# A change to a kernel

A Trainium2 kernel in raw Bass. Each change is traced through the code before it is run; then its result is given, and at the end why.

## The inputs

The reference program's inputs, by name, type and shape:

~~~text
L0_attn_a_x: float32 [8, 256, 128]
L0_attn_a_w_qkv: float32 [3072, 128]
L0_attn_a_w_out: float32 [128, 1024]
L0_attn_a_rel_bias: float32 [255, 16]
L0_attn_b_w_kv_down: float32 [128, 128]
L0_attn_b_w_kv_up: float32 [128, 2048]
L0_attn_b_w_q: float32 [128, 1024]
L0_attn_b_w_out: float32 [1024, 128]
L0_ffn_Wr: float32 [128, 8]
L0_ffn_br: float32 [8]
L0_ffn_ln_g: float32 [128]
L0_ffn_ln_b: float32 [128]
L0_ffn_W1: float32 [8, 128, 512]
L0_ffn_b1: float32 [8, 512]
L0_ffn_W2: float32 [8, 512, 128]
L0_ffn_b2: float32 [8, 128]
~~~

## The kernel

This version passes the check below. Parts that the changes do not touch are left out, as marked.

~~~python
from contextlib import ExitStack
import numpy as np
import concourse.bass as bass
from concourse import mybir
# ... lines 5 to 10 stand in the diff
NT = 16
NB = 8
# ... lines 13 to 18 stand in the diff
class Counter:
    def __init__(self, handle, step=1):
        self.handle, self.step, self.n = handle, step, 0
    def up(self, ins):
        ins.then_inc(self.handle, self.step)
        self.n += self.step
        return self, self.n
class Waits:
    def __init__(self):
        self.seen = {}
    def __call__(self, eng, *marks):
        for m in marks:
# ... lines 31 to 33 left out
            key = (eng.engine, c)
            if self.seen.get(key, 0) < v:
                eng.wait_ge(c.handle, v)
                self.seen[key] = v
def build(nc, t):
    pe, dve, act, pool, sp = nc.tensor, nc.vector, nc.scalar, nc.gpsimd, nc.sync
    ctx = ExitStack()
    names = [0]
    def sem(name, step=1):
        return Counter(ctx.enter_context(nc.semaphore(name)), step)
    wait = Waits()
    c_pe, c_dve, c_act, c_pool = sem("c_pe"), sem("c_dve"), sem("c_act"), sem("c_pool")
    def sb(name, shape, dt=F32, scope=None):
        return (scope or ctx).enter_context(nc.sbuf_tensor(name, shape, dt))
# ... lines 48 to 65 stand in the diff
    b1s = sb("b1s", [128, 512], F32R)
# ... lines 67 to 73 stand in the diff
    ident = sb("ident", [128, 128])
    tri = sb("tri", [128, 128])
    ones = sb("ones", [128, 128])
    lng, lnb = sb("lng", [128, 128]), sb("lnb", [128, 128])
    brb = sb("brb", [128, NE])
    wr = sb("wr", [128, NE])
    half = sb("half", [128, 16])
    stats = sb("stats", [128, 2, 6])
# ... lines 82 to 88 stand in the diff
    iota_s = sb("iota_s", [128, NS])
    cT = sb("cT", [128, 16])
    base = ExitStack()
    a_ring = [sb(f"ring{i}", [128, 2, 2, 256], scope=base) for i in range(3)]
    a_pt = [sb(f"pt{i}", [128, 2, 512], scope=base) for i in range(2)]
    a_th = [sb(f"th{i}", [128, 512], F32R, scope=base) for i in range(2)]
    a_tl = [sb(f"tl{i}", [128, 512], F32R, scope=base) for i in range(2)]
    a_v = [sb(f"v{i}", [128, 2, 1024], scope=base) for i in range(2)]
    a_oh = sb("oh", [128, 8, 256], F32R, scope=base)
    a_ol = sb("ol", [128, 8, 256], F32R, scope=base)
    a_xh = sb("xh", [128, 2, 128], scope=base)
    a_ph = sb("ph", [128, 2, 128], scope=base)
    a_pT = sb("pT", [128, 256], scope=base)
    a_xth = [sb(f"xth{i}", [128, 256], F32R, scope=base) for i in range(2)]
    a_xtl = [sb(f"xtl{i}", [128, 256], F32R, scope=base) for i in range(2)]
    a_mn = [sb(f"mn{i}", [128, 4], scope=base) for i in range(3)]
    a_sm = [sb(f"sm{i}", [128, 4], scope=base) for i in range(3)]
    a_rs = [sb(f"rs{i}", [128, 4], scope=base) for i in range(3)]
    s2 = sb("s2", [128, 2, 6], scope=base)
    m2 = sb("m2", [128, 2, 2], scope=base)
    r2 = sb("r2", [128, 2], scope=base)
    b_only = ExitStack()
    a_lth = [sb(f"lth{i}", [128, 256], F32R, scope=b_only) for i in range(2)]
# ... lines 112 to 118 stand in the diff
    wqn = sb("wqn", [128, 8, 128], scope=pre)
    wkn = sb("wkn", [128, 8, 128], scope=pre)
    wvn = sb("wvn", [128, 8, 128], scope=pre)
# ... lines 122 to 140 stand in the diff
    bq = sb("bq", [128, 1024], scope=fs)
    bu = sb("bu", [128, 2048], scope=fs)
    bqT = sb("bqT", [128, 8, 128], scope=fs)
    bkT = sb("bkT", [128, 8, 128], scope=fs)
    bkd = sb("bkd", [128, 128], scope=fs)
    bo = sb("bo", [128, 8, 128], scope=fs)
    fs.close()
    xv = t["x"].rearrange("b (s p) d -> p (b s) d", p=128)
    ov = t["out"].rearrange("b (s p) d -> p (b s) d", p=128)
    d_x = load(x[:, :, :], xv)
    wq3 = t["w_qkv"].rearrange("(d c h) x -> c d h x", c=3, h=16)
    c_w = dma_sem()
    for j, w in enumerate((wqn, wkn, wvn)):
        for hh in range(2):
            d_w = load(w[64 * hh:64 * hh + 64, :, :], wq3[j, :, hh::2, :], c=c_w, eng=act if hh else sp)
    d_won = load(won[:, :], t["w_out_a"])
    d_T = load(a_T[:, 0:16, :], t["bias"], eng=act)
    d_wr = load(wr[:, :], t["Wr"])
    c_b = dma_sem()
    load(lng[:, :], t["ln_g"].rearrange("(a d) -> a d", a=1).broadcast_to((128, 128)), c=c_b)
    load(lnb[:, :], t["ln_b"].rearrange("(a d) -> a d", a=1).broadcast_to((128, 128)), c=c_b)
    d_b = load(brb[:, :], t["br"].rearrange("(a d) -> a d", a=1).broadcast_to((128, NE)), c=c_b)
    def setup(ins):
        k = c_pool.up(ins)
        wait(pool, k)
        return k
    setup(pool.memset(ident[:, :], 0.0))
    k_id = setup(pool.affine_select(out=ident[:, :], in_=ident[:, :], compare_op=ALU.not_equal, fill=1.0,
                                    base=0, pattern=[[-1, 128]], channel_multiplier=1))
    k_h = setup(pool.memset(half[:, :], -0.5))
# ... lines 171 to 177 stand in the diff
    for row in (0, 32):
        setup(pool.iota(pidi[row:row + NE, :], pattern=[[0, 1]], base=0, channel_multiplier=1))
        k_pid = setup(pool.tensor_copy(pid[row:row + NE, :], pidi[row:row + NE, :]))
    setup(pool.iota(iota_i[:, :], pattern=[[1, 32]], base=0, channel_multiplier=0))
# ... lines 182 to 193 stand in the diff
        if he is act:
            i = act.activation(high, src, ACT.Copy, scale=1.0 if scale is None else scale)
        else:
            i = he.tensor_copy(high, src)
        a = cnt[id(he)].up(i)
        wait(le, a, *after)
        if scale is None:
            i = le.tensor_tensor(low, src, high.bitcast(F32), ALU.subtract)
        else:
            i = le.scalar_tensor_tensor(low, src, scale, high.bitcast(F32), ALU.mult, ALU.subtract)
        return a, cnt[id(le)].up(i)
    def three(out, ah, al, bh, bl, first=True, last=True):
        pe.matmul(out, ah, bh, start=first, stop=False)
        pe.matmul(out, al, bh, start=False, stop=False)
        return pe.matmul(out, ah, bl, start=False, stop=last)
    def tr(out, src):
        return pe.transpose(out, src, ident[:, :])
    def products(q, k, banks):
        marks = []
        for g in range(2):
            for hh in range(2):
                bank = banks[2 * g + hh]
                rows = slice(64 * hh, 64 * hh + 64)
                for j in range(4):
                    i = pe.matmul(bank[:, 128 * j:128 * j + 128], q[rows, 4 * g + j, :], k[rows, 4 * g + j, :],
                                  start=True, stop=True)
                m = c_pe.up(i)
                v = [w[:, :].rearrange("p (c h n) -> p h c n", h=2, n=128)[:, hh, 4 * g:4 * g + 4, :] for w in (mh, ml)]
                marks += split(*v, bank[:, :].rearrange("p (c n) -> p c n", c=4), [m], scale=-0.125)
        return marks
    free = [None] * 8
    wait(pe, d_w, k_id)
    k_m = []
    k_m += products(wqn, wkn, ps[0:4])
    for g in range(2):
        bank = ps[4 + g]
        for j in range(4):
            i = tr(bank[:, 128 * j:128 * j + 128], wvn[:, 4 * g + j, :])
        k = c_pe.up(i)
        r = slice(512 * g, 512 * g + 512)
        k_m += split(wvh[:, r], wvl[:, r], bank[:, :], [k])
    wait(pe, d_won)
    for g in range(2):
        bank = ps[6 + g]
        for j in range(4):
            i = tr(bank[:, 128 * j:128 * j + 128], won[:, 512 * g + 128 * j:512 * g + 128 * j + 128])
        k = c_pe.up(i)
        w = wo[:, 4 * g:4 * g + 4, :]
        k_m += split(w[:, :, 0:128], w[:, :, 128:256], bank[:, :].rearrange("p (c n) -> p c n", c=4), [k])
    wait(pool, d_T, k_T0)
    tc = a_T[:, 0:16, 255:256]
    wait(dve, d_T)
    k = c_dve.up(dve.tensor_copy(cT[:, :], tc.rearrange("p a b -> p (a b)")))
    wait(dve, k)
    k_T = c_dve.up(dve.tensor_tensor(a_T[:, 0:16, :], cT[:, :].rearrange("p (a b) -> p a b", b=1).broadcast_to((128, 16, 256)),
                                     a_T[:, 0:16, :], ALU.subtract))
    k_weights = k_m + [k_T, k_T0]
    stage_free = [None, None]
    chunks = []
    for e in range(NE):
        r = slice(512 * e, 512 * e + 512)
        chunks.append((w1h[:, r], w1l[:, r], t["W1"][e]))
        w = w2[:, 4 * e:4 * e + 4, :]
        chunks.append((w[:, :, 0:128], w[:, :, 128:256], t["W2"][e].rearrange("(c p) d -> p c d", p=128)))
    c_st = [dma_sem(), dma_sem()]
    k_ff = [None]
    def stage_chunk(n):
        if n >= len(chunks):
            return
        h, l, src = chunks[n]
        s = stage[n % 2]
        dst = s[:, :] if len(src.shape) == 2 else s[:, :].rearrange("p (c d) -> p c d", c=4)
        d = load(dst, src, after=[stage_free[n % 2]], c=c_st[n % 2])
        _, stage_free[n % 2] = split(h, l, dst, [d], he=pool, le=pool)
        k_ff[0] = stage_free[n % 2]
    def stage_bias(src, dst, w):
        s, c = stage[0], c_st[0]
        for row in (0, 32):
            d = load(s[row:row + NE, 0:w], src, after=[stage_free[0]], c=c)
        wait(pool, d, (c_pool, c_pool.n))
        setup(pool.tensor_copy(dst[0:NE, :], s[0:NE, 0:w]))
        setup(pool.tensor_copy(dst[32:32 + NE, :], s[32:32 + NE, 0:w]))
        stage_free[0] = setup(pool.tensor_tensor(dst[32:32 + NE, :], s[32:32 + NE, 0:w],
                                                     dst[32:32 + NE, :].bitcast(F32), ALU.subtract))
        k_ff[0] = stage_free[0]
    def norm_a(src, st, m, r, after):
        wait(dve, *after)
        for j in range(2):
            k = c_dve.up(dve.bn_stats(st[:, j, :], src[:, j, :]))
        wait(dve, k)
        for j in range(2):
            k = c_dve.up(dve.bn_aggr(m[:, j, :], st[:, j, :]))
        wait(dve, k)
        k = c_dve.up(dve.tensor_scalar(r[:, :], m[:, :, 1], EPS, None, ALU.add))
        wait(pool, k, k_h)
        return c_pool.up(pool.tensor_tensor(r[:, :], r[:, :], half[:, 0:2], ALU.pow))
    def norm_b(dst, src, m, r, k, *after):
        wait(dve, k, *after)
        for j in range(2):
            k = c_dve.up(dve.tensor_scalar(dst[:, j, :], src[:, j, :], m[:, j, 0:1], r[:, j:j + 1],
                                           ALU.subtract, ALU.mult))
        return k
    def gain(dst, k):
        wait(pool, k, d_b)
        bc = lambda a: a[:, :].rearrange("p (a d) -> p a d", a=1).broadcast_to((128, 2, 128))
        k = c_pool.up(pool.tensor_tensor(dst, dst, bc(lng), ALU.mult))
        wait(pool, k)
        return c_pool.up(pool.tensor_tensor(dst, dst, bc(lnb), ALU.add))
    def attention(stage_b, x_ready, w_ready, table, table_ready, extra):
# ... lines 303 to 309 stand in the diff
        def pre_a(b):
            k_r1[b] = norm_a(x[:, 2 * b:2 * b + 2, :], stats, mv, rstd, [x_ready(b), k_x.get(b - 1)])
# ... lines 312 to 344 stand in the diff
            for hh in range(2):
                h = 2 * c + hh
                r = slice(128 * h, 128 * h + 128)
                i = three(PT_[:, 256 * hh:256 * hh + 256], mh[:, r], ml[:, r], a_xth[b % 2][:, :], a_xtl[b % 2][:, :])
            k = k_T_[u] = c_pe.up(i)
            k_tH[u], k_tL[u] = split(a_th[u % 2][:, :], a_tl[u % 2][:, :], PT_[:, :], [k, k_S.get(u - 2)])
        def S(u):
            b, c = divmod(u, 8)
            H, L, marks = key(b)
            wait(pe, k_tH[u], k_tL[u], *marks[b])
# ... lines 355 to 362 stand in the diff
                    i = three(bank[:, 256 * it:256 * it + w], a_th[u % 2][:, q], a_tl[u % 2][:, q],
                              H[b % 2][:, 0:w], L[b % 2][:, 0:w])
                k = c_pe.up(i)
                wait(dve, k, k_TR.get(2 * (u - 3) + hh), table_ready)
                for it in range(2):
                    w = 128 if causal and it == 0 else 256
                    k2 = c_dve.up(dve.tensor_tensor_reduce(
                        ring[:, hh, it, 0:w], bank[:, 256 * it:256 * it + w], table(2 * c + hh, it), 1.0, BIG,
                        ALU.add, ALU.min, mn[:, 2 * hh + it:2 * hh + it + 1]))
                k_mn[n] = k2
                wait(act, k2, k_nrm.get(u - 3))
                for it in range(2):
                    w = 128 if causal and it == 0 else 256
                    q = slice(2 * hh + it, 2 * hh + it + 1)
                    k3 = c_act.up(act.activation(ring[:, hh, it, 0:w], ring[:, hh, it, 0:w], ACT.Exp,
                                                 bias=mn[:, q], scale=-1.0, accum_out=sm[:, q]))
            k_S[u] = k
            k_exp[u] = k3
        def weigh(u):
            ring, sm, rs = a_ring[u % 3], a_sm[u % 3], a_rs[u % 3]
            k3 = k_exp[u]
            wait(dve, k3)
            k4 = c_dve.up(dve.reciprocal(rs[:, :], sm[:, :]))
            wait(pool, k4, k3)
            for hh in range(2):
                for it in range(2):
                    w = 128 if causal and it == 0 else 256
                    q = slice(2 * hh + it, 2 * hh + it + 1)
                    k5 = c_pool.up(pool.tensor_scalar(ring[:, hh, it, 0:w], ring[:, hh, it, 0:w], rs[:, q], 1.0,
                                                      ALU.mult, ALU.mult))
            k_nrm[u] = k5
        def TR(u):
            ring = a_ring[u % 3]
            wait(pe, k_nrm[u])
            for hh in range(2):
                n = 2 * u + hh
                bank = PP[hh]
                wait(pe, k_PT.get(n - 2))
                for jt in range(2):
                    for it in range(2):
                        if causal and jt > it:
                            continue
                        i = tr(bank[:, 256 * jt + 128 * it:256 * jt + 128 * it + 128],
                               ring[:, hh, it, 128 * jt:128 * jt + 128])
                k = k_TR[n] = c_pe.up(i)
                eng, cnt = (dve, c_dve) if hh else (act, c_act)
                wait(eng, k, k_PV.get(u - 2))
                cp = dve.tensor_copy if hh else act.copy
                if causal:
                    cp(a_pt[u % 2][:, hh, 0:256], bank[:, 0:256])
                    k_PT[n] = cnt.up(cp(a_pt[u % 2][:, hh, 384:512], bank[:, 384:512]))
                else:
                    k_PT[n] = cnt.up(cp(a_pt[u % 2][:, hh, :], bank[:, :]))
        def PV(u):
            b, c = divmod(u, 8)
            wait(pe, k_PT[2 * u], k_PT[2 * u + 1], V[(b, 3)], k_O.get(u - 1))
            for jt in range(2):
                lo = 128 if causal and jt == 1 else 0
                for hh in range(2):
                    i = pe.matmul(PO[64 * hh:64 * hh + 64, lo:256],
                                  a_v[b % 2][:, jt, 128 * c + 64 * hh:128 * c + 64 * hh + 64],
                                  a_pt[u % 2][:, hh, 256 * jt + lo:256 * jt + 256], start=(jt == 0), stop=(jt == 1))
# ... lines 425 to 431 stand in the diff
                    pe.matmul(PX[:, 256 * j:256 * j + 256], a_oh[:, c, r], wo[:, c, :], start=(c == 0), stop=False)
                    i = pe.matmul(PX[:, 256 * j:256 * j + 128], a_ol[:, c, r], wo[:, c, 0:128],
                                  start=False, stop=(c == 7))
            k = k_out[b] = c_pe.up(i)
            xx = x[:, 2 * b:2 * b + 2, :]
# ... lines 437 to 475 stand in the diff
        pre_a(0)
        pre_a2(0)
# ... lines 478 to 484 stand in the diff
                    values(*divmod(s, 8))
            if 2 <= s <= n_u + 1:
                weigh(s - 2)
            if 1 <= s <= n_u:
                S(s - 1)
            for lag, what in ((-6, pre_a), (-5, pre_a2), (-3, pre_b), (-2, pre_c if stage_b else None)):
                b = at(s, lag)
                if b and what:
                    what(b)
            if 3 <= s < n_u + 3:
                TR(s - 3)
            if (b := at(s, 12)) is not None:
# ... lines 497 to 544 stand in the diff
        a, o = f_e[1], [f_e[2], f_e[3], f_e[4]]
        for n, d in enumerate((1, 2, 4)):
# ... lines 547 to 577 stand in the diff
        wait(pe, k_ei)
# ... lines 579 to 587 stand in the diff
                           [k, k_hm.get(4 * (g - 2) + 3)])
        def H(s):
            g, j = divmod(s, 4)
            bank = ps[2 + s % 2]
            wait(pe, *k_x[g], k_h.get(s - 2), k_ff[0], k_sel)
            r = slice(128 * j, 128 * j + 128)
            e = pe.value_load(f_ei[0:1, s:s + 1], min_val=0, max_val=NE - 1)
            wh, wl = w1h[:, bass.ds(e * 512, 512)], w1l[:, bass.ds(e * 512, 512)]
            three(bank[:, :], f_xth[g % 2][:, r], f_xtl[g % 2][:, r], wh, wl, last=False)
            i = pe.matmul(bank[:, :], f_sel[:, s:s + 1].broadcast_to((128, 128)), b1s[:, :], start=False, stop=True)
            k = k_hm[s] = c_pe.up(i)
            wait(act, k, k_th.get(s - 2))
            k_h[s] = c_act.up(act.activation(f_h[s % 2][:, :], bank[:, :], ACT.Relu))
        def HT(s):
            bank = ps[4 + s % 2]
            wait(pe, k_h[s], k_ht.get(s - 2, (None, None))[1])
            for f in range(4):
                i = tr(bank[:, 128 * f:128 * f + 128], f_h[s % 2][:, 128 * f:128 * f + 128])
            k = k_th[s] = c_pe.up(i)
            k_ht[s] = split(f_hth[s % 2][:, :], f_htl[s % 2][:, :], bank[:, :], [k, k_ym.get(s - 2)])
        def Y(s):
            bank = ps[6 + s % 2]
            wait(pe, *k_ht[s], k_y.get(s - 2))
            e = pe.value_load(f_ei[0:1, s:s + 1], min_val=0, max_val=NE - 1)
            o = bank[:, 0:128]
            for f in range(4):
                r = slice(128 * f, 128 * f + 128)
                pe.matmul(bank[:, 0:256], f_hth[s % 2][:, r],
                          w2[:, bass.ds(e * 4 + f, 1), :].rearrange("p a n -> p (a n)"), start=(f == 0), stop=False)
                pe.matmul(o, f_htl[s % 2][:, r],
                          w2[:, bass.ds(e * 4 + f, 1), 0:128].rearrange("p a n -> p (a n)"), start=False, stop=False)
            i = pe.matmul(o, f_sel[:, s:s + 1].broadcast_to((128, 128)), b2s[:, :], start=False, stop=True)
            k = k_ym[s] = c_pe.up(i)
# ... lines 621 to 631 stand in the diff
            if 1 <= s <= NS:
# ... lines 633 to 651 stand in the diff
        return marks
    def all_done():
        return [(c, c.n) for c in (c_pe, c_dve, c_act, c_pool) if c.n]
    def barrier():
        m = all_done()
# ... lines 657 to 677 stand in the diff
    d_bd = load(bkd[:, :], t["w_kv_down"])
    d_bo = load(bo[:, :, :], t["w_out_b"].rearrange("(c p) n -> p c n", p=128))
    k_wb = []
    def weights_b():
        n = 0
        for src, dst, d in ((bq, bqT, d_bq), (bu, bkT, d_bu)):
            for g in range(2):
                bank = ps[2 + n]
                n += 1
                wait(pe, d)
                for j in range(4):
                    i = tr(bank[:, 128 * j:128 * j + 128], src[:, 512 * g + 128 * j:512 * g + 128 * j + 128])
                k = c_pe.up(i)
                wait(act, k)
                k = c_act.up(act.copy(dst[:, 4 * g:4 * g + 4, :], bank[:, :].rearrange("p (a b) -> p a b", a=4)))
        wait(pe, k)
        k_wb.extend(products(bqT, bkT, ps[2:6]))
        k_wb.extend(split(wvh[:, :], wvl[:, :], bu[:, 1024:2048], [d_bu]))
# ... lines 696 to 709 stand in the diff
    last = []
# ... lines 711 to 717 stand in the diff
        "L0_attn_b_w_q", "L0_attn_b_w_out", "L0_ffn_Wr", "L0_ffn_br", "L0_ffn_ln_g", "L0_ffn_ln_b",
        "L0_ffn_W1", "L0_ffn_b1", "L0_ffn_W2", "L0_ffn_b2"]
_SHORT = {"L0_attn_a_x": "x", "L0_attn_a_w_qkv": "w_qkv", "L0_attn_a_w_out": "w_out_a",
          "L0_attn_b_w_kv_down": "w_kv_down", "L0_attn_b_w_kv_up": "w_kv_up", "L0_attn_b_w_q": "w_q",
          "L0_attn_b_w_out": "w_out_b", "L0_ffn_Wr": "Wr", "L0_ffn_br": "br", "L0_ffn_ln_g": "ln_g",
          "L0_ffn_ln_b": "ln_b", "L0_ffn_W1": "W1", "L0_ffn_b1": "b1", "L0_ffn_W2": "W2", "L0_ffn_b2": "b2"}
def kernel(**inputs):
    import concourse.bacc as bacc
    from concourse.bass_utils import run_bass_kernel_spmd
    nc = bacc.Bacc("TRN2", target_bir_lowering=False, num_devices=1)
    arrays, t = {}, {}
    def give(name, a):
        arrays[f"in_{name}"] = a
        t[name] = nc.dram_tensor(f"in_{name}", a.shape, mybir.dt.from_np(a.dtype), kind="ExternalInput").ap()
# ... lines 732 to 737 left out
    t["out"] = nc.dram_tensor("out_0", (8, 256, 128), F32, kind="ExternalOutput").ap()
# ... lines 739 to 741 left out
~~~

## The check

Each version is built for the chip and then run in the instruction-level simulator with its race detector on. The run must end, and the outputs must be finite and agree with the reference within bounds. A version can fail by a data race, a semaphore race, a deadlock, NaN or inf, wrong values, a read of memory that it has not written, or a refusal by the build. The simulator fills memory that was never written with NaN and refuses most reads of bytes that still belong to an earlier tile.

## Change 1, to the kernel above

~~~diff
--- before.py
+++ after.py
@@ -5,6 +5,7 @@
 F32 = mybir.dt.float32
 F32R = mybir.dt.float32r
 I32 = mybir.dt.int32
+U32 = mybir.dt.uint32
 ALU = mybir.AluOpType
 ACT = mybir.ActivationFunctionType
 AX = mybir.AxisListType.X
@@ -13,6 +14,9 @@
 NC = 8
 NE = 8
 NS = 23
+REG = 2048 + 128
+XROWS = NE * REG + 7 * 128
+NOWHERE = 1 << 20
 EPS = 1e-5
 BIG = 3.0e38
 MASKED = 1.0e30
@@ -48,18 +52,28 @@
     def dma_sem():
         names[0] += 1
         return sem(f"d{names[0]}", 16)
+    class Spare:
+        def __init__(self):
+            self.free, self.n = {3: None, 7: None}, 3
+        def take(self):
+            self.n = 10 - self.n
+            wait(pe, self.free[self.n])
+            return ps[self.n], self.n
+    spare = Spare()
     def load(dst, src, eng=None, after=(), c=None):
         eng = eng or sp
         wait(eng, *after)
         c = c or dma_sem()
         return c.up(eng.dma_start(dst, src))
     ps = [ctx.enter_context(nc.psum_tensor(f"ps{i}", [128, 512], F32)) for i in range(8)]
-    PT_, PX = ps[0], ps[7]
-    PS = ps[1:4]
+    PT_ = ps[0]
+    PS = ps[1:3]
     PP = ps[4:6]
     PO = ps[6]
-    xs_dram = nc.dram_tensor("xs_scratch", (NS * 128, 128), F32).ap()
-    ys_dram = nc.dram_tensor("ys_scratch", (NS * 128, 128), F32).ap()
+    xs_dram = nc.dram_tensor("xs_scratch", (XROWS, 129), F32).ap()
+    ys_dram = nc.dram_tensor("ys_scratch", (NT * 128, 128), F32).ap()
+    c_sc, c_ys, c_pad = dma_sem(), dma_sem(), dma_sem()
+    d_row = [None]
     x = sb("x", [128, NT, 128])
     w1h, w1l = sb("w1h", [128, NE * 512], F32R), sb("w1l", [128, NE * 512], F32R)
     w2 = sb("w2", [128, NE * 4, 256], F32R)
@@ -67,7 +81,14 @@
     b2s = sb("b2s", [128, 128], F32R)
     pid = sb("pid", [128, 1])
     pidi = sb("pidi", [128, 1], I32)
-    xn = sb("xn", [128, NT, 128])
+    xn = sb("xn", [128, NT, 129])
+    gate = sb("gate", [128, NT])
+    posi = sb("posi", [128, NT], I32)
+    posf = sb("posf", [128, 2])
+    run, runi = sb("run", [128, NE]), sb("runi", [128, NE], I32)
+    bas, hot = sb("bas", [128, 2, NE]), sb("hot", [128, 2, NE])
+    gsub, gexp, gmx = sb("gsub", [128, 2, NE]), sb("gexp", [128, 2, NE]), sb("gmx", [128, 2])
+    padt = sb("padt", [128, 129])
     mh, ml = sb("mh", [128, 16 * 128], F32R), sb("ml", [128, 16 * 128], F32R)
     wvh, wvl = sb("wvh", [128, 1024], F32R), sb("wvl", [128, 1024], F32R)
     wo = sb("wo", [128, 8, 256], F32R)
@@ -82,7 +103,7 @@
     mv = sb("mv", [128, 2, 2])
     rstd = sb("rstd", [128, 2])
     kdh, kdl = sb("kdh", [128, 128], F32R), sb("kdl", [128, 128], F32R)
-    lg = sb("lg", [128, NT, NE])
+    lg = sb("lg", [128, 2, NE])
     iota_i = sb("iota_i", [128, 32], I32)
     iota_e = sb("iota_e", [128, NE])
     iota_k = sb("iota_k", [128, 16])
@@ -112,7 +133,8 @@
     a_ltl = [sb(f"ltl{i}", [128, 256], F32R, scope=b_only) for i in range(2)]
     b_cm = sb("cm", [128, 256], scope=b_only)
     b_only.close()
-    a_T = sb("T", [128, 17, 256], scope=base)
+    a_TA = sb("T", [128, 16 * 256 + 128], scope=base)
+    a_T = a_TA[:, 0:4096].rearrange("p (h n) -> p h n", h=16)
     stage = [sb(f"stage{i}", [128, 512], scope=base) for i in range(2)]
     base.close()
     pre = ExitStack()
@@ -122,19 +144,17 @@
     won = sb("won", [128, 1024], scope=pre)
     pre.close()
     fs = ExitStack()
-    f_xs = sb("f_xs", [128, NS, 128], scope=fs)
+    f_xs = sb("f_xs", [128, NS, 129], scope=fs)
     f_ys = sb("f_ys", [128, NS, 128], scope=fs)
     f_xth = [sb(f"f_xth{i}", [128, 512], F32R, scope=fs) for i in range(2)]
     f_xtl = [sb(f"f_xtl{i}", [128, 512], F32R, scope=fs) for i in range(2)]
     f_h = [sb(f"f_h{i}", [128, 512], scope=fs) for i in range(2)]
     f_hth = [sb(f"f_hth{i}", [128, 512], F32R, scope=fs) for i in range(2)]
     f_htl = [sb(f"f_htl{i}", [128, 512], F32R, scope=fs) for i in range(2)]
-    f_oh = [sb(f"f_oh{i}", [128, NT, NE], scope=fs) for i in range(8)]
-    f_s = [sb(f"f_s{i}", [128, NT], scope=fs) for i in range(6)]
     f_e = [sb(f"f_e{i}", [128, NE], scope=fs) for i in range(6)]
-    f_g = sb("f_g", [128, NS, NE], scope=fs)
+    f_g, f_g2 = sb("f_g", [128, NS, NE], scope=fs), sb("f_g2", [128, NS, NE], scope=fs)
     f_k16 = sb("f_k16", [128, NE, 16], scope=fs)
-    f_i = sb("f_i", [128, NT], I32, scope=fs)
+    f_row, f_ri = sb("f_row", [128, NS], scope=fs), sb("f_ri", [128, NS], I32, scope=fs)
     f_ei = sb("f_ei", [128, NS], I32, scope=fs)
     f_ef = sb("f_ef", [128, NS], scope=fs)
     f_sel = sb("f_sel", [128, NS], F32R, scope=fs)
@@ -171,7 +191,7 @@
     setup(pool.memset(ones[:, :], 1.0))
     k_tri = setup(pool.affine_select(out=tri[:, :], in_=ones[:, :], compare_op=ALU.is_gt, fill=0.0,
                                      base=0, pattern=[[1, 128]], channel_multiplier=-1))
-    k_T0 = setup(pool.memset(a_T[:, 16, :], 0.0))
+    k_T0 = setup(pool.memset(a_TA[:, 4096:4224], 0.0))
     setup(pool.memset(b1s[:, :].bitcast(F32), 0.0))
     k_b0 = setup(pool.memset(b2s[:, :].bitcast(F32), 0.0))
     setup(pool.memset(pid[:, :], -1.0))
@@ -182,12 +202,12 @@
     setup(pool.tensor_copy(iota_s[:, :], iota_i[:, 0:NS]))
     setup(pool.tensor_scalar(iota_k[:, :], iota_i[:, 0:16], 128.0, 0.0, ALU.mult, ALU.add))
     k_iota = setup(pool.tensor_scalar(iota_e[:, :], iota_i[:, 0:NE], -1.0, float(NE), ALU.mult, ALU.add))
-    c_z = dma_sem()
-    d_zero = [None]
-    def fill_zero(s):
-        if 0 <= s < NS:
-            wait(sp, k_T0)
-            d_zero[0] = c_z.up(sp.dma_start(xs_dram[128 * s:128 * s + 128, :], a_T[:, 16, 0:128]))
+    setup(pool.memset(padt[:, 0:128], 0.0))
+    k_padt = setup(pool.memset(padt[:, 128:129].bitcast(I32), NOWHERE))
+    k_tok = setup(pool.iota(xn[:, :, 128:129].bitcast(I32).rearrange("p t a -> p (t a)"), pattern=[[128, NT]], base=0,
+                            channel_multiplier=1))
+    d_empty = load(xs_dram[NE * REG:XROWS, :].rearrange("(k p) d -> p k d", p=128),
+                   padt[:, :].rearrange("p (k d) -> p k d", k=1).broadcast_to((128, 7, 129)), after=[k_padt])
     def split(high, low, src, after, scale=None, he=act, le=dve):
         wait(he, *after)
         cnt = {id(act): c_act, id(dve): c_dve, id(pool): c_pool}
@@ -303,7 +323,7 @@
         causal = stage_b
         xT, lT, V = {}, {}, {}
         k_T_, k_tH, k_tL, k_S, k_mn, k_exp, k_nrm, k_TR, k_PT, k_PV, k_O, k_OH = ({} for _ in range(12))
-        k_out, k_xh_free, k_psx, k_post = {}, [None], [None], {}
+        k_out, k_xh_free, k_post = {}, [None], {}
         k_x = {}
         last_T = {}
         k_r1 = {}
@@ -312,33 +332,37 @@
         def pre_a2(b):
             k_x[b] = norm_b(a_xh, x[:, 2 * b:2 * b + 2, :], mv, rstd, k_r1[b], k_xh_free[0])
         def pre_b(b):
-            wait(pe, k_x[b], k_psx[0], k_id)
+            PX, n = spare.take()
+            wait(pe, k_x[b], k_id)
             for j in range(2):
                 i = tr(PX[:, 128 * j:128 * j + 128], a_xh[:, j, :])
             k = c_pe.up(i)
             k_xh_free[0] = k
-            gone = [k_S.get(8 * (b - 2) + 7), k_V.get((b - 2, 3))] if not stage_b else [k_lat.get(b - 2), k_T_.get(8 * (b - 2) + 7)]
+            gone = ([k_lat.get(b - 2), k_T_.get(8 * (b - 2) + 7)] if stage_b
+                    else [k_S.get(8 * (b - 2) + 7), k_V.get((b - 2, 3))])
             xT[b] = split(a_xth[b % 2][:, :], a_xtl[b % 2][:, :], PX[:, 0:256], [k, *gone])
-            k_psx[0] = xT[b][1]
+            spare.free[n] = xT[b][1]
         k_lat = {}
         k_V = {}
         def pre_c(b):
-            wait(pe, *xT[b], k_psx[0], *w_ready)
+            PX, n = spare.take()
+            wait(pe, *xT[b], *w_ready)
             k = k_lat[b] = c_pe.up(three(PX[:, 0:256], kdh[:, :], kdl[:, :], a_xth[b % 2][:, :], a_xtl[b % 2][:, :]))
             lT[b] = split(a_lth[b % 2][:, :], a_ltl[b % 2][:, :], PX[:, 0:256],
                           [k, k_S.get(8 * (b - 2) + 7), k_V.get((b - 2, 3))])
-            k_psx[0] = lT[b][1]
+            spare.free[n] = lT[b][1]
         def key(b):
             return (a_lth, a_ltl, lT) if stage_b else (a_xth, a_xtl, xT)
         def values(b, n):
             H, L, marks = key(b)
             j, half_ = n // 2, n % 2
-            wait(pe, *marks[b], k_psx[0], *w_ready)
+            PX, m = spare.take()
+            wait(pe, *marks[b], *w_ready)
             r = slice(512 * half_, 512 * half_ + 512)
             c = slice(128 * j, 128 * j + 128)
             k = k_V[(b, n)] = c_pe.up(three(PX[:, :], H[b % 2][:, c], L[b % 2][:, c], wvh[:, r], wvl[:, r]))
             wait(act, k, k_PV.get(8 * (b - 2) + 7))
-            k_psx[0] = V[(b, n)] = c_act.up(act.copy(a_v[b % 2][:, j, r], PX[:, :]))
+            spare.free[m] = V[(b, n)] = c_act.up(act.copy(a_v[b % 2][:, j, r], PX[:, :]))
         def T(u):
             b, c = divmod(u, 8)
             wait(pe, *xT[b], *w_ready, k_tL.get(u - 1))
@@ -355,8 +379,8 @@
             ring, mn, sm, rs = a_ring[u % 3], a_mn[u % 3], a_sm[u % 3], a_rs[u % 3]
             for hh in range(2):
                 n = 2 * u + hh
-                bank = PS[n % 3]
-                wait(pe, k_mn.get(n - 3))
+                bank = PS[n % 2]
+                wait(pe, k_mn.get(n - 2))
                 for it in range(2):
                     w = 128 if causal and it == 0 else 256
                     q = slice(256 * hh + 128 * it, 256 * hh + 128 * it + 128)
@@ -425,7 +449,8 @@
             k = k_PV[u] = c_pe.up(i)
             k_OH[u], k_O[u] = split(a_oh[:, c, :], a_ol[:, c, :], PO[:, 0:256], [k, k_out.get(b - 1)])
         def out(b):
-            wait(pe, k_O[8 * b + 7], k_OH[8 * b + 7], k_psx[0], *w_ready)
+            PX, n = spare.take()
+            wait(pe, k_O[8 * b + 7], k_OH[8 * b + 7], *w_ready)
             for j in range(2):
                 for c in range(8):
                     r = slice(128 * j, 128 * j + 128)
@@ -437,39 +462,44 @@
             px = PX[:, :].rearrange("p (a h d) -> p h a d", a=2, h=2)
             wait(dve, k, k_x[b])
             for h in range(2):
-                k = k_psx[0] = c_dve.up(dve.tensor_tensor(xx, px[:, h, :, :], xx, ALU.add))
+                k = spare.free[n] = c_dve.up(dve.tensor_tensor(xx, px[:, h, :, :], xx, ALU.add))
                 wait(dve, k)
             k_post[b] = norm_a(xx, s2, m2, r2, [k])
         def post_a(b):
             k = k_post[b] = norm_b(a_ph, x[:, 2 * b:2 * b + 2, :], m2, r2, k_post[b], k_phpe[0], k_phdve[0])
             k_lg2[b] = norm_a(a_ph, s2, m2, r2, [k])
         def post_a2(b):
-            xx = xn[:, 2 * b:2 * b + 2, :]
+            xx = xn[:, 2 * b:2 * b + 2, 0:128]
             k = k_phdve[0] = norm_b(xx, a_ph, m2, r2, k_lg2[b])
-            k_xn.append(gain(xx, k))
-        k_lg2 = {}
-        k_xn = []
-        k_lg = []
-        k_phdve = [None]
+            k_xn[b] = gain(xx, k)
+        k_lg2, k_xn, k_hot, k_pre = {}, {}, {}, {}
+        k_phdve, k_pT_free, k_pT, k_phpe = [None], [None], [None], [None]
+        pre_bank = {}
         def post_b(b):
-            wait(pe, k_post[b], k_psx[0])
+            PX, n = spare.take()
+            wait(pe, k_post[b])
             for j in range(2):
                 i = tr(PX[:, 128 * j:128 * j + 128], a_ph[:, j, :])
             k = k_phpe[0] = c_pe.up(i)
             wait(act, k, k_pT_free[0])
-            k_psx[0] = k_pT[0] = c_act.up(act.copy(a_pT[:, :], PX[:, 0:256]))
-        k_pT_free, k_pT, k_phpe = [None], [None], [None]
+            spare.free[n] = k_pT[0] = c_act.up(act.copy(a_pT[:, :], PX[:, 0:256]))
         def post_c(b):
+            PX, n = spare.take()
             wait(pe, k_pT[0], d_wr)
             for j in range(2):
                 i = pe.matmul(PX[:, 8 * j:8 * j + 8], a_pT[:, 128 * j:128 * j + 128], wr[:, :], start=True, stop=True)
             k = k_pT_free[0] = c_pe.up(i)
-            wait(dve, k, d_b)
-            k_psx[0] = c_dve.up(dve.tensor_tensor(
-                lg[:, 2 * b:2 * b + 2, :], PX[:, 0:16].rearrange("p (a e) -> p a e", a=2),
-                brb[:, :].rearrange("p (a e) -> p a e", a=1).broadcast_to((128, 2, NE)), ALU.add))
-            k_lg.append(k_psx[0])
+            k_hot[b] = choose(b, PX, n, k)
+        def post_d(b):
+            PX, n = spare.take()
+            wait(pe, k_hot[b], k_tri)
+            h = hot[:, :, :].rearrange("p t e -> p (t e)")
+            pe.matmul(PX[:, 0:16], tri[:, :], h, start=True, stop=True)
+            pre_bank[b] = PX, n, c_pe.up(pe.matmul(PX[:, 16:32], ones[:, :], h, start=True, stop=True))
+        def post_e(b):
+            d_row[0] = place(b, *pre_bank[b], k_xn[b])
         n_u = 8 * NB
+        POST = ((14, post_a), (15, post_a2), (15, post_b), (16, post_c), (17, post_d), (18, post_e))
         def at(s, lag):
             b, c = divmod(s - lag, 8)
             return b if c == 0 and 0 <= b < NB else None
@@ -478,7 +508,7 @@
         pre_b(0)
         if stage_b:
             pre_c(0)
-        for s in range(n_u + 10):
+        for s in range(n_u + 12):
             if s < n_u:
                 T(s)
                 if s % 8 < 4:
@@ -497,48 +527,59 @@
                 out(b)
             if 4 <= s < n_u + 4:
                 PV(s - 4)
-            for lag, what in ((13, post_a), (14, post_a2), (14, post_b), (15, post_c)):
+            for lag, what in POST:
                 if (b := at(s, lag)) is not None:
                     what(b)
             extra(s)
-        return k_xn, k_lg
-    def experts(k_xn, k_lg, first, finish, fill):
-        E3 = lambda a: a.rearrange("p (t e) -> p t e", e=1).broadcast_to((128, NT, NE))
-        T3 = lambda a: a.rearrange("p (t e) -> p t e", t=1).broadcast_to((128, NT, NE))
-        A, B, C, D, OH, IN, TOT, CUM = f_oh
-        mx, sm, gate, mk, pos = f_s[0:5]
-        def V(i):
-            k = c_dve.up(i)
-            wait(dve, k)
-            return k
-        wait(dve, *k_lg)
-        L3 = lg[:, :, :]
-        k0 = V(dve.tensor_reduce(mx[:, :], L3, AX, ALU.max))
-        k1 = V(dve.tensor_tensor(A[:, :, :], L3, E3(mx[:, :]), ALU.subtract))
+    def V(i):
+        k = c_dve.up(i)
+        wait(dve, k)
+        return k
+    def start_rows():
+        V(dve.tensor_scalar(run[:, :], iota_s[:, 0:NE], float(REG), None, ALU.mult))
+    def choose(b, PX, n, k):
+        E3 = lambda a: a.rearrange("p (t e) -> p t e", e=1).broadcast_to((128, 2, NE))
+        T3 = lambda a: a.rearrange("p (t e) -> p t e", t=1).broadcast_to((128, 2, NE))
+        wait(dve, k, d_b, k_iota)
+        spare.free[n] = V(dve.tensor_tensor(lg[:, :, :], PX[:, 0:16].rearrange("p (t e) -> p t e", t=2),
+                                            T3(brb[:, :]), ALU.add))
+        V(dve.tensor_reduce(gmx[:, :], lg[:, :, :], AX, ALU.max))
+        k1 = V(dve.tensor_tensor(gsub[:, :, :], lg[:, :, :], E3(gmx[:, :]), ALU.subtract))
         wait(act, k1)
-        k2 = c_act.up(act.activation(B[:, :, :], A[:, :, :], ACT.Exp))
-        V(dve.tensor_tensor(C[:, :, :], L3, E3(mx[:, :]), ALU.is_ge))
-        V(dve.tensor_tensor(D[:, :, :], C[:, :, :], T3(iota_e[:, :]), ALU.mult))
-        V(dve.tensor_reduce(mk[:, :], D[:, :, :], AX, ALU.max))
-        k_oh = V(dve.tensor_tensor(OH[:, :, :], D[:, :, :], E3(mk[:, :]), ALU.is_equal))
-        wait(pe, k_oh, k_tri)
-        ohf = OH[:, :, :].rearrange("p t e -> p (t e)")
-        pe.matmul(ps[0][:, 0:128], tri[:, :], ohf, start=True, stop=True)
-        k_c = c_pe.up(pe.matmul(ps[1][:, 0:128], ones[:, :], ohf, start=True, stop=True))
+        k2 = c_act.up(act.activation(gexp[:, :, :], gsub[:, :, :], ACT.Exp))
+        V(dve.tensor_tensor(hot[:, :, :], lg[:, :, :], E3(gmx[:, :]), ALU.is_ge))
+        V(dve.tensor_tensor(hot[:, :, :], hot[:, :, :], T3(iota_e[:, :]), ALU.mult))
+        V(dve.tensor_reduce(gmx[:, :], hot[:, :, :], AX, ALU.max))
+        k3 = V(dve.tensor_tensor(hot[:, :, :], hot[:, :, :], E3(gmx[:, :]), ALU.is_equal))
         wait(dve, k2)
-        V(dve.tensor_reduce(sm[:, :], B[:, :, :], AX, ALU.add))
-        k_gate = V(dve.reciprocal(gate[:, :], sm[:, :]))
-        wait(dve, k_c)
-        f3 = lambda a: a.rearrange("p (t e) -> p t e", e=NE)
-        V(dve.tensor_copy(TOT[:, :, :], f3(ps[1][:, 0:128])))
-        src, dst = TOT, CUM
-        for d in (1, 2, 4, 8):
-            dve.tensor_copy(dst[:, 0:d, :], src[:, 0:d, :])
-            V(dve.tensor_tensor(dst[:, d:, :], src[:, d:, :], src[:, 0:NT - d, :], ALU.add))
-            src, dst = dst, (A if d % 4 == 1 else (B if d == 2 else C))
-        inc = src
+        V(dve.tensor_reduce(gmx[:, :], gexp[:, :, :], AX, ALU.add))
+        V(dve.reciprocal(gate[:, 2 * b:2 * b + 2], gmx[:, :]))
+        return k3
+    def place(b, PX, n, k, k_rows):
+        wait(dve, k)
+        tot = PX[:, 16:32].rearrange("p (t e) -> p t e", t=2)
+        V(dve.tensor_copy(bas[:, 0, :], run[:, :]))
+        V(dve.tensor_tensor(bas[:, 1, :], tot[:, 0, :], bas[:, 0, :], ALU.add))
+        V(dve.tensor_tensor(run[:, :], tot[:, 1, :], bas[:, 1, :], ALU.add))
+        spare.free[n] = V(dve.tensor_tensor(bas[:, :, :], PX[:, 0:16].rearrange("p (t e) -> p t e", t=2),
+                                            bas[:, :, :], ALU.add))
+        V(dve.tensor_tensor(bas[:, :, :], bas[:, :, :], hot[:, :, :], ALU.mult))
+        V(dve.tensor_reduce(posf[:, :], bas[:, :, :], AX, ALU.add))
+        k1 = V(dve.tensor_copy(posi[:, 2 * b:2 * b + 2], posf[:, :]))
+        wait(pool, k1, k_rows, k_tok)
+        for j in (2 * b, 2 * b + 1):
+            d = c_sc.up(pool.indirect_dma_start(
+                xs_dram, bass.IndirectOffsetOnAxis(ap=posi[:, j:j + 1].bitcast(U32), axis=0), xn[:, j, :], None))
+        return d
+    def experts(finish, fill):
+        V(dve.tensor_copy(runi[:, :], run[:, :]))
+        k_run = (c_dve, c_dve.n)
+        for e in range(NE):
+            wait(act, k_run, k_padt)
+            r = act.value_load(runi[0:1, e:e + 1], min_val=0, max_val=NE * REG)
+            d_pad = c_pad.up(act.dma_start(xs_dram[bass.ds(r, 128), :], padt[:, :]))
         tot = f_e[0]
-        V(dve.tensor_copy(tot[:, :], inc[:, NT - 1, :]))
+        V(dve.scalar_tensor_tensor(tot[:, :], iota_s[:, 0:NE], -float(REG), run[:, :], ALU.mult, ALU.add))
         V(dve.tensor_tensor(f_k16[:, :, :], tot[:, :].rearrange("p (e k) -> p e k", k=1).broadcast_to((128, NE, 16)),
                             iota_k[:, :].rearrange("p (e k) -> p e k", e=1).broadcast_to((128, NE, 16)), ALU.is_gt))
         V(dve.tensor_reduce(f_e[1][:, :], f_k16[:, :, :], AX, ALU.add))
@@ -547,31 +588,28 @@
             dve.tensor_copy(o[n][:, 0:d], a[:, 0:d])
             V(dve.tensor_tensor(o[n][:, d:], a[:, d:], a[:, 0:NE - d], ALU.add))
             a = o[n]
-        V(dve.tensor_tensor(f_e[5][:, :], a[:, :], f_e[1][:, :], ALU.subtract))
-        V(dve.tensor_scalar(f_e[5][:, :], f_e[5][:, :], 128.0, None, ALU.mult))
-        V(dve.tensor_tensor(IN[:, :, :], inc[:, :, :], TOT[:, :, :], ALU.subtract))
-        V(dve.tensor_tensor(IN[:, :, :], f3(ps[0][:, 0:128]), IN[:, :, :], ALU.add))
-        V(dve.tensor_tensor(IN[:, :, :], IN[:, :, :], T3(f_e[5][:, :]), ALU.add))
-        V(dve.tensor_tensor(IN[:, :, :], IN[:, :, :], OH[:, :, :], ALU.mult))
-        V(dve.tensor_reduce(pos[:, :], IN[:, :, :], AX, ALU.add))
-        k_pos = V(dve.tensor_copy(f_i[:, :], pos[:, :]))
+        V(dve.tensor_scalar(f_e[5][:, :], f_e[1][:, :], -128.0, float(REG), ALU.mult, ALU.add))
         V(dve.tensor_tensor(f_g[:, :, :], iota_s[:, :].rearrange("p (s e) -> p s e", e=1).broadcast_to((128, NS, NE)),
                             a[:, :].rearrange("p (s e) -> p s e", s=1).broadcast_to((128, NS, NE)), ALU.is_ge))
+        V(dve.tensor_tensor(f_g2[:, :, :], f_g[:, :, :],
+                            f_e[5][:, :].rearrange("p (s e) -> p s e", s=1).broadcast_to((128, NS, NE)), ALU.mult))
+        V(dve.tensor_reduce(f_row[:, :], f_g2[:, :, :], AX, ALU.add))
+        V(dve.scalar_tensor_tensor(f_row[:, :], iota_s[:, :], 128.0, f_row[:, :], ALU.mult, ALU.add))
+        k_row = V(dve.tensor_copy(f_ri[:, :], f_row[:, :]))
+        wait(sp, k_row, d_row[0], d_pad, d_empty)
+        c_xs = [dma_sem() for _ in range(6)]
+        groups = [(4 * g, min(4 * g + 4, NS)) for g in range(6)]
+        d_xs = []
+        for g, (a0, a1) in enumerate(groups):
+            for s in range(a0, a1):
+                r = sp.value_load(f_ri[0:1, s:s + 1], min_val=0, max_val=XROWS - 128)
+                d = c_xs[g].up(sp.dma_start(f_xs[:, s, :], xs_dram[bass.ds(r, 128), :]))
+            d_xs.append(d)
         V(dve.tensor_reduce(f_ef[:, :], f_g[:, :, :], AX, ALU.add))
         V(dve.tensor_scalar(f_ef[:, :], f_ef[:, :], float(NE - 1), None, ALU.min))
         k_ei = V(dve.tensor_copy(f_ei[:, :], f_ef[:, :]))
         wait(dve, k_pid)
         k_sel = V(dve.tensor_scalar(f_sel[:, :], f_ef[:, :], pid[:, 0:1], None, ALU.is_equal))
-        c_sc = dma_sem()
-        wait(pool, k_pos, *k_xn, d_zero[0])
-        for j in range(NT):
-            d_sc = c_sc.up(pool.indirect_dma_start(
-                xs_dram, bass.IndirectOffsetOnAxis(ap=f_i[:, j:j + 1].bitcast(mybir.dt.uint32), axis=0), xn[:, j, :], None))
-        wait(sp, d_sc)
-        groups = [(4 * g, min(4 * g + 4, NS)) for g in range(6)]
-        xsv = xs_dram.rearrange("(s p) d -> p s d", p=128)
-        ysv = ys_dram.rearrange("(s p) d -> p s d", p=128)
-        d_xs = [load(f_xs[:, a0:a1, :], xsv[:, a0:a1, :]) for a0, a1 in groups]
         fill()
         k_x, k_h, k_th, k_y = {}, {}, {}, {}
         k_hm, k_xfree, k_ht, k_ym = {}, {}, {}, {}
@@ -579,9 +617,9 @@
         def XT(g):
             a0, a1 = groups[g]
             bank = ps[g % 2]
-            wait(pe, d_xs[g], k_x.get(g - 2, (None, k_gate))[1])
+            wait(pe, d_xs[g], k_x.get(g - 2, (None, k_ei))[1])
             for s in range(a0, a1):
-                i = tr(bank[:, 128 * (s - a0):128 * (s - a0) + 128], f_xs[:, s, :])
+                i = tr(bank[:, 128 * (s - a0):128 * (s - a0) + 128], f_xs[:, s, 0:128])
             k = c_pe.up(i)
             n = 128 * (a1 - a0)
             k_x[g] = split(f_xth[g % 2][:, 0:n], f_xtl[g % 2][:, 0:n], bank[:, 0:n],
@@ -621,11 +659,15 @@
             wait(dve, k)
             k_y[s] = c_dve.up(dve.tensor_reduce(f_ys[:, s, :], bank[:, 0:256].rearrange("p (h d) -> p d h", h=2),
                                                 AX, ALU.add))
-        d_ys = []
+        def back(s):
+            wait(pool, k_y[s])
+            return c_ys.up(pool.indirect_dma_start(
+                ys_dram, bass.IndirectOffsetOnAxis(ap=f_xs[:, s, 128:129].bitcast(U32), axis=0), f_ys[:, s, :], None,
+                bounds_check=NT * 128 - 1, oob_is_err=False))
         XT(0)
         XT(1)
         for s in range(NS + 2):
-            if 0 <= s < NS:
+            if s < NS:
                 H(s)
             if s % 4 == 3 and s // 4 + 2 < 6:
                 XT(s // 4 + 2)
@@ -633,19 +675,15 @@
                 HT(s - 1)
             if s >= 2:
                 Y(s - 2)
-                for a0, a1 in groups:
-                    if s - 2 == a1 - 1:
-                        d_ys.append(load(ysv[:, a0:a1, :], f_ys[:, a0:a1, :], after=[k_y[s - 2]]))
-        wait(pool, *d_ys)
-        c_ga = dma_sem()
-        got = f_xs
+                d = back(s - 2)
+        ysv = ys_dram.rearrange("(s p) d -> p s d", p=128)
+        d_yt = [load(xn[:, 4 * g:4 * g + 4, 0:128], ysv[:, 4 * g:4 * g + 4, :], eng=(sp, act)[g % 2], after=[d])
+                for g in range(4)]
+        barrier()
         marks = []
         for j in range(NT):
-            d = c_ga.up(pool.indirect_dma_start(
-                got[:, j, :], None, ys_dram, bass.IndirectOffsetOnAxis(ap=f_i[:, j:j + 1].bitcast(mybir.dt.uint32), axis=0)))
-        wait(dve, d, k_gate)
-        for j in range(NT):
-            k = c_dve.up(dve.scalar_tensor_tensor(x[:, j, :], got[:, j, :], gate[:, j:j + 1], x[:, j, :],
+            wait(dve, d_yt[j // 4])
+            k = c_dve.up(dve.scalar_tensor_tensor(x[:, j, :], xn[:, j, 0:128], gate[:, j:j + 1], x[:, j, :],
                                                   ALU.mult, ALU.add))
             marks.append(k)
             finish(j, k)
@@ -657,21 +695,21 @@
         for eng in (pe, dve, act, pool, sp):
             wait(eng, *m)
     barrier()
+    start_rows()
     def extra_a(s):
-        fill_zero(s - 36)
         if s % 2 == 0 and s // 2 < 16:
             stage_chunk(s // 2)
         if s == 34:
             stage_bias(t["b1"], b1s, 512)
         if s == 40:
             stage_bias(t["b2"], b2s, 128)
-    TA = a_T[:, :, :].rearrange("p a b -> p (a b)")
+    TA = a_TA
     def table_a(h, it):
         if it == 1:
             return TA[:, 256 * h:256 * h + 256]
         o = TA[:, 256 * h + 128:256 * h + 256]
         return bass.AP(o.tensor, o.offset, [list(o.ap[0]), [4096 - 256 * h - 128, 2], [1, 128]])
-    k_xn, k_lg = attention(False, lambda b: d_x, k_weights, table_a, k_T, extra_a)
+    attention(False, lambda b: d_x, k_weights, table_a, k_T, extra_a)
     barrier()
     d_bq = load(bq[:, :], t["w_q"])
     d_bu = load(bu[:, :], t["w_kv_up"])
@@ -696,14 +734,14 @@
         k_wb.extend(split(wo[:, :, 0:128], wo[:, :, 128:256], bo[:, :, :], [d_bo]))
         k_wb.extend(split(kdh[:, :], kdl[:, :], bkd[:, :], [d_bd]))
         wait(pe, *k_wb)
-    experts(k_xn, k_lg, True, lambda j, k: None, weights_b)
-    barrier()
+    k_x2 = experts(lambda j, k: None, weights_b)
+    start_rows()
     CM = b_cm[:, :]
     k = c_pool.up(pool.memset(CM, 0.0))
     wait(pool, k)
     k_cm = c_pool.up(pool.affine_select(out=CM, in_=CM, compare_op=ALU.is_ge, fill=MASKED, base=128,
                                         pattern=[[-1, 256]], channel_multiplier=1))
-    k_xn, k_lg = attention(True, lambda b: None, k_wb,
+    attention(True, lambda b: k_x2[2 * b + 1], k_wb,
                            lambda h, it: CM if it == 1 else CM[:, 128:256], k_cm, lambda s: None)
     barrier()
     c_o = dma_sem()
@@ -711,7 +749,7 @@
     def finish(j, k):
         if j % 4 == 3:
             last.append(load(ov[:, j - 3:j + 1, :], x[:, j - 3:j + 1, :], after=[k], c=c_o))
-    experts(k_xn, k_lg, False, finish, lambda: None)
+    experts(finish, lambda: None)
     wait(sp, last[-1])
     ctx.close()
 _INS = ["L0_attn_a_x", "L0_attn_a_w_qkv", "L0_attn_a_w_out", "L0_attn_b_w_kv_down", "L0_attn_b_w_kv_up",
~~~

### Trace

**Step 1. Diff, in order.**
- Constants: `REG`=2176, `XROWS`=8·2176+896=18304, `NOWHERE`=2^20, U32.
- `Spare` alternates banks 3 and 7; `PS` shrinks to banks 1 and 2.
- `xs_dram` becomes (18304,129), `ys_dram` (2048,128); `c_sc`, `c_ys`, `c_pad` persist.
- SBUF: `xn` gets column 128; gate, posi, run, bas, hot, padt and others are new; `lg` and `a_T` shrink; f_ buffers change.
- Setup: zero fill goes; `padt`, token iota and `d_empty` arrive.
- `pre_b`, `pre_c`, `values`, `out`, `post_b`, `post_c` use `spare`; S uses `n % 2`.
- Routing moves into attention: `choose`, `post_d`, `place`.
- `experts`: pad DMAs, dynamic row loads, scatter back by token, loads into `xn`, internal barrier.
- Driver: `start_rows`, `x_ready` from `k_x2`, outer barrier removed.

**Step 2. Space, in bytes per partition.** Persistent: x 8192, w1 32768, w2 32768, b1s/b2s 2560, pid/pidi 8, xn 8256, new small tensors 64+64+8+32+32+64+64+64+64+8+516=980, mh/ml 16384, wvh/wvl 8192, wo 8192, remaining constants 4228 with kdh/kdl and the new lg. Sum 122528 (8+4+32 fractions included: 8192+32768+32768+2560+8+8256+980+32768+4228=122528). Base before T is 68824, T 16896, stage 4096: 89816. Total 212344 against about 208 KiB. Rounding each tensor to 32 adds 392, giving 212736, still inside. Growth over the old layout is 84 bytes unrounded. The fs scope reaches about 72 KB, below base. It fits, narrowly.

**Step 3. Spare banks.** Can a bank be retaken before its reader is recorded? Per s mod 8: `values` takes at 0,1,2,3, `out` at 4, `pre_b` at 5, `pre_c` at 6, `post_b` at 7, `post_c` at 0, `post_d` at 1. All but `post_d` set `free` in the same call. For b up to 5, `post_d` at 8b+17 takes bank X after `values`. At 8b+18 `values` takes Y, then `post_e` runs `place`, which sets `free[X]`. The next take, at 8b+19, gets X and waits. For any b at most one take lies between: for b = 6 and 7 `values` no longer runs and none does. In `pre_b` the recorded mark is the low half's, and `split` makes that engine wait for the high half's mark, so both readers are covered. First take is bank 7, used by the weight setup; `barrier()` before `start_rows()` closes that.

**Step 4. Score banks.** `PS[n % 2]` waits `k_mn.get(n - 2)`, the last reduction of the same bank. n=0,1 have none, after a barrier; n=127 waits on 125. Agrees.

**Step 5. Last trips.** `range(n_u + 12)` ends at s=75. Block 7: out 68, post_a 70, post_a2/post_b 71, post_c 72, post_d 73, post_e 74. All run. `k_xn[b]` exists since 15 precedes 18.

**Step 6. choose and place.** `hot` is rewritten in `choose(b+1)`; PE read it in `post_d(b)`, and `place(b)` waits for that PE mark. `gexp`: ACT's rewrite waits `k1`, a later DVE mark than its former reader. `gmx` is reused only after `V`. Each DVE operation has at most one PSUM tensor input, matching the Trainium skill's PSUM page. Two `start=True` matmuls use disjoint columns and never accumulate, so the bits cleared by the second do no harm. `bas[0]`=run, `bas[1]`=run+tot0, run+=both; `tri` counts lower partitions. Positions are right and below 2^24.

**Step 7. Row arithmetic.** For expert e with count c, rows are 2176e..2176e+c−1; the pad writes [run, run+128), ending by 2176(e+1) even for c=2048. Block s of expert e: 128s+Σ(2176−128·cnt) = 2176e+128(s−cum). Past the last block: 17408+128(s−total). With total ≥16 and s ≤22 the maximum is 18176 = `XROWS - 128`, inside the seven blocks of `d_empty`. No unwritten row is read. Maximum total is 23 = `NS`.

**Step 8. Do pads race scatters?** ACT waits only `k_run`, not `c_sc`. Scatter rows lie below each run[e], pad rows from run[e] up, and `d_empty` starts at 17408; actual bytes are disjoint. SP waits `k_row, d_row[0], d_pad, d_empty` before reading. Each is the full count of its counter, so a shared semaphore is sound. The second phase's scatters follow the first phase's reads through PE, which waited on every `d_xs`. How the detector bounds a register-held address is not printed.

**Step 9. Token column.** iota gives 128t+p, after which norm and gain write only 0:128, as does `d_yt`. Offsets reach `f_xs[:, s, 128]` as raw bits; the transpose takes 0:128. Pads carry 2^20 and `bounds_check=2047` skips them. Each token is written once, so all 2048 `ys_dram` rows are filled, and destinations are unique as the Trainium skill's DMA page requires. `back` waits `k_y[s]`, which follows H's wait on the loaded group.

**Step 10. Barrier moved inward.** `barrier()` covers only compute counters. Does pool's CM memset hit bytes that `back` DMAs still read? Pool never waits `c_ys`. f_xs and f_ys occupy fs bytes 0..23647. CM starts near 68824+4096=72920. No overlap. Their aliases, ring and pt, are first written after `pre_a(0)` waits `k_x2[1]`, which follows DVE's `wait(dve, d_yt[j // 4])`; those loads were issued after `after=[d]`. Closed. The fused adds after the barrier touch only x, xn and gate.

**Step 11. xn, posi, runi, gate reuse.** SP saw `d_row`; ACT reaches it through d, pool, DVE, PE and `d_xs`. posi rewritten in phase two follows the same chain. `runi` read by ACT is rewritten only after barriers. `gate` is DVE-ordered with marks waited.

**Step 12. Table and names.** `TA[:, 4096:4224]` is the only upper part used by the hand-built AP, step 4096−256h−128; the new size covers it. `V` inside attention is a local dict, but `choose` and `place` see the build-level function. `d_zero`, `k_gate`, `d_ys` have no remaining use. `barrier` is defined before `experts` is called. Every wait names an earlier emitted instruction, so no cycle appears.

**Step 13. Weighing.** No fault is found. The riskiest new access is the unordered pad and `d_empty` writes beside indirect scatters; disjoint rows and SP's four-mark wait close it, if the detector uses real addresses. The next risk is the tight SBUF total. The forecast is a pass.

Verdict before the run: it passes the check (chance of passing: 77 in 100).

### Result

The version failed with a data race.

~~~text
RaceCondition: Serialization hazard (Pool instruction with Q7 core 2 reading SBUF partitions 32-47 then Pool instruction with Q7 core 0 reading SBUF partitions 32-47): the earlier instruction completes at semaphore $104 >= 96 and engine Pool has only waited for $104 >= 0 when the current instruction issues; two Q7 cores both reading, or both writing, the same 16 SBUF partitions at the same time can corrupt data and hang the Pool engine (seen on trn2 hardware). Make the Pool engine wait for the earlier instruction's completion before it issues the current one.
Earlier instruction:
I-3252 :  PL DMACopy out=[dt.float32@xs_scratch_set:[[129, 18304], [1, 129]]] in=[dt.float32@xn_set+645:[[2064, 128], [1, 129]], dt.uint32@posi_set+5:[[16, 128], [1, 1]], R[Pool_last_index_3250]] queue=qPoolDynamic mode=Copy oob_is_err=True cce_op=AluOpType.bypass single_packet=False ant_dge_precooked=False  update:S[d1]+=16
Current instruction:
I-3260 :  PL TensorCopy wait:S[c_pool]>=203 out=[dt.float32r@b1s_set+16384:[[512, 8], [1, 512]]] in=[dt.float32@stage0_set+16384:[[512, 8], [1, 512]]]  update:S[c_pool]++1
~~~

## Trying a fix

At s=34, `post_e(2)` calls `place`, whose two scatters use `posi` columns 4 and 5. The message's earlier instruction has `posi_set+5`, so it is the sixth scatter, and 6·16 gives its 96 on `c_sc`. Its Q7 core 2 reads partitions 32-47. `extra(34)` then runs `stage_bias` for `b1s`; its copy from `s[32:32 + NE, 0:w]` counts cores from partition 32, so core 0 reads 32-47. Pool waited only for `d` and `c_pool`, while scatters increment `c_sc`; hence `>= 0`. Moving the scatters into `attention` set this off. The repair needs a Pool wait on the newest scatter before those copies. Placed in `stage_bias`, it also covers `b2s` at s=40 and leaves the other scatters unheld. The other printed row-32 Pool instructions, for `pid`, precede every scatter.

~~~diff
--- before.py
+++ after.py
@@ -291,5 +291,5 @@
         for row in (0, 32):
             d = load(s[row:row + NE, 0:w], src, after=[stage_free[0]], c=c)
-        wait(pool, d, (c_pool, c_pool.n))
+        wait(pool, d, (c_pool, c_pool.n), d_row[0])
         setup(pool.tensor_copy(dst[0:NE, :], s[0:NE, 0:w]))
         setup(pool.tensor_copy(dst[32:32 + NE, :], s[32:32 + NE, 0:w]))
~~~

At s=34 and s=40 `d_row[0]` holds `c_sc` at 96, covering all six scatters issued so far; later ones start after the row-32 operations, each of which `setup` waits for. The scatters depend on nothing after this wait, so no cycle appears, and no space is added. The main remaining risk is a fault hidden behind this one, in the register-addressed pad writes beside scatters or the later loads. A pass is more likely than not. Chance of passing: 77 in 100.

The patched version passed the check.

The run confirms that the wait on `d_row[0]` clears the reported pair and that the program passes the check; the patched version was not run on a chip. The patch cures the fault in both calls of `stage_bias`. It gives up a little overlap: the copy of rows 0 to 7 at s=34 also waits, though only the operations that start at partition 32 need it.

## Why change 1 failed

The rule that decides the case, two cores on one group of 16 partitions, comes from the message. The Trainium skill's GPSIMD reference adds that consecutive Pool instructions are no barrier between cores. Before the change the same copies ran during attention, while scatters were issued only in `experts`, after `barrier()`. A chip could be harmed: the hazard is real on trn2, with corruption or a hung Pool engine.

The trace in hindsight. No step visited `stage_bias`. The diff shows it only in context lines, the calls under `if s == 34:` and `if s == 40:`, and its body stands unchanged in the kernel. Step 8 asked only whether the DMAs' rows in DRAM overlap and whether their readers and the later scatters are ordered by waits. It assumed that a scatter matters only through its data bytes, not through the partitions that the Q7 cores read for it.

Step 5 already had the lag of 18, and 8·2+18=34 is exactly the trip of the bias copy. Listing the Pool instructions after `place` with their start partitions would have exposed `s[32:32 + NE, 0:w]` with no wait on `c_sc`.

Step 10 noticed "Pool never waits `c_ys`" and closed it on byte overlap alone. That is too narrow a test for Pool neighbours, though the CM memset it examined starts at partition 0, where the core map agrees. Its list of aliases is also short: ring and pt end at byte 20480 of the scope, so `a_th` lies under `f_ys` up to byte 23647 too. Its first write, in T(0), waits for `xT[0]` and so follows `pre_a(0)` as well, and the conclusion stands. Step 13 therefore ranked the wrong access as riskiest. The byte sums of step 2 and the row arithmetic of step 7 recount correctly.

To carry over. When a change moves indirect DMAs on the Pool queue among existing Pool compute, list the Pool instructions that can follow before a wait on the DMA's semaphore, and the Pool compute that may still be running when the DMA is issued. Check any whose operand starts at a partition other than 0 for a different Q7 core that also reads, or also writes, the same 16 partitions, even if the bytes are unrelated.
